# A change to a kernel

A Trainium2 kernel in raw Bass. Each change is traced through the code before it is run; then its result is given, and at the end why.

## The inputs

From the reference program:

~~~python
kernel_name = 'mk_flamingo_gated_d2_seqx_r4_3fc0b2'
~~~

The reference program's inputs, by name, type and shape:

~~~text
x: float32 [8, 112, 256]
ctx_1024: float32 [8, 375, 256]
mask_BxS_ik0: int32 [8, 112]
mask_BxS_ff1: float32 [8, 112]
mask_BxS2_ik0: int32 [8, 375]
g_xattn: float32 [2]
g_ffn: float32 [2]
L0_xattn_wq: float32 [256, 256]
L0_xattn_wk: float32 [256, 256]
L0_xattn_wv: float32 [256, 256]
L0_xattn_wo: float32 [256, 256]
L0_xattn_bq: float32 [256]
L0_xattn_bk: float32 [256]
L0_xattn_bv: float32 [256]
L0_xattn_bo: float32 [256]
L0_ffn_W: float32 [8, 256, 256]
L0_ffn_b: float32 [8, 256]
L0_ffn_Wg: float32 [8, 256]
L0_ffn_bg: float32 [8]
L1_xattn_Ws: float32 [256, 256]
L1_xattn_W: float32 [256, 256]
L1_xattn_w: float32 [256, 1]
L1_xattn_b: float32 [1, 256]
L1_xattn_Wcw: float32 [1, 256]
L1_xattn_bcw: float32 [1]
L1_xattn_Wcb: float32 [1, 256]
L1_xattn_bcb: float32 [1]
L1_ffn_mosa_router_w: float32 [256, 8]
L1_ffn_mosa_wqkv: float32 [256, 8, 192]
L1_ffn_mosa_wo: float32 [512, 256]
L1_ffn_dense_wqkv: float32 [256, 8, 192]
L1_ffn_dense_wo: float32 [512, 256]
~~~

## The kernel

This version passes the check below. Parts that the changes do not touch are left out, as marked.

~~~python
import concourse.bass as bass
from concourse import mybir
from contextlib import ExitStack
F32 = mybir.dt.float32
I32 = mybir.dt.int32
U32 = mybir.dt.uint32
ALU = mybir.AluOpType
ACT = mybir.ActivationFunctionType
AX_X = mybir.AxisListType.X
B, T, D = 8, 112, 256
TC = 375
DC = D // 128
PAIRS = B // 2
KT = 125
NKT = TC // KT
H0, DH0, PAD0 = 16, 16, 32
NE = 8
NH, HP = 8, 64
ROT = 32
KSEL = T // 8
CH = 16
NCH = -(-TC // CH)
TCP = NCH * CH
FRONT = TCP - TC
TCS = TCP + CH
NPAIRS = B * NCH // 2
NSTEPS = 2 * NPAIRS
SEG = 8
POOL_ROWS = 5
RING = 4
LOWEST = -3.4028234663852886e38
MASKED = -1e30
CONST = {}
# ... lines 34 to 38 left out
NCONST = _at
class Attention:
# ... lines 41 to 57 left out
    def tile(self, g):
        return self.score_sb[0:T, g % RING, 0:self.nh * self.keys]
    def heads(self, g):
        return self.tile(g).rearrange("p (h k) -> p h k", h=self.nh)
    def tensor(self, pe, i, scores, values, after):
        n = self.nh * self.nkt
        def do_scores(g):
            pe.wait_ge(self.scores_taken[g % 2], i * (self.tiles // 2) + g // 2)
            scores(g, self.score_ps[g % 2]).then_inc(self.scores_full, 1)
        def do_transposes(g):
            pe.wait_ge(self.probs_ready, i * self.tiles + g + 1)
            pe.wait_ge(self.probsT_taken[g % 2], i * (self.tiles // 2) + g // 2)
            for j in range(n):
                last = pe.transpose(self.probsT_ps[g % 2][0:self.kt, j * T:(j + 1) * T],
                                    self.tile(g)[:, j * self.kt:(j + 1) * self.kt], self.ident[0:T, 0:T])
            last.then_inc(self.probsT_full[g % RING], 1)
# ... lines 74 to 82 left out
    def vector(self, dve, i, mask, after):
        def first(g):
            dve.wait_ge(self.scores_full, i * self.tiles + g + 1)
            dve.wait_ge(self.probsT_full[g % RING], i * (self.tiles // RING) + g // RING)
            ps = self.score_ps[g % 2][0:T, 0:self.nh * self.keys].rearrange("p (h k) -> p h k", h=self.nh)
            dve.tensor_tensor(self.heads(g), ps, mask(g), ALU.add).then_inc(self.scores_taken[g % 2], 1)
            dve.wait_ge(self.scores_taken[g % 2], i * (self.tiles // 2) + g // 2 + 1)
            dve.tensor_reduce(self.max_sb[0:T, g % RING, 0:self.nh], self.heads(g), AX_X, ALU.max)\
               .then_inc(self.max_ready, 1)
        def second(g):
            dve.wait_ge(self.exp_ready, i * self.tiles + g + 1)
            dve.tensor_reduce(self.sum_sb[0:T, g % RING, 0:self.nh], self.heads(g), AX_X, ALU.add)\
               .then_inc(self.sum_ready, 1)
            dve.wait_ge(self.sum_ready, i * self.tiles + g + 1)
            dve.reciprocal(self.recip_sb[0:T, g % RING, 0:self.nh], self.sum_sb[0:T, g % RING, 0:self.nh])\
               .then_inc(self.recip_ready, 1)
# ... lines 99 to 106 left out
        def shift(g):
            before(g)
            pool.wait_ge(self.max_ready, i * self.tiles + g + 1)
            m = self.max_sb[0:T, g % RING, 0:self.nh].unsqueeze(2).to_broadcast([T, self.nh, self.keys])
            pool.tensor_tensor(self.heads(g), self.heads(g), m, ALU.subtract).then_inc(self.shifted, 1)
        def divide(g):
            pool.wait_ge(self.recip_ready, i * self.tiles + g + 1)
            r = self.recip_sb[0:T, g % RING, 0:self.nh].unsqueeze(2).to_broadcast([T, self.nh, self.keys])
            pool.tensor_tensor(self.heads(g), self.heads(g), r, ALU.mult).then_inc(self.probs_ready, 1)
# ... lines 116 to 122 left out
    def scalar(self, act, i, after):
        def exp(g):
            act.wait_ge(self.shifted, i * self.tiles + g + 1)
            act.activation(self.tile(g), self.tile(g), ACT.Exp, scale=self.scale).then_inc(self.exp_ready, 1)
        def take(g):
            act.wait_ge(self.probsT_full[g % RING], i * (self.tiles // RING) + g // RING + 1)
            act.wait_ge(self.values_done[g % 2], i * (self.tiles // 2) + g // 2)
            cols = self.nh * self.nkt * T
            act.activation(self.probsT_sb[g % 2][0:self.kt, 0:cols], self.probsT_ps[g % 2][0:self.kt, 0:cols],
                           ACT.Copy).then_inc(self.probsT_taken[g % 2], 1)
        for g in range(RING):
            exp(g)
# ... lines 135 to 139 left out
class Chain:
    def __init__(self, eng, sem, i, per, scratch=None):
        self.eng, self.sem, self.base, self.per, self.n, self.scratch = eng, sem, i * per, per, 0, scratch
    def __call__(self, ins, carry=False):
        self.n += 1
        ins.then_inc(self.sem, 1)
        self.eng.wait_ge(self.sem, self.base + self.n)
        if carry:
            self.eng.memset(self.scratch, 0.0)
    def end(self):
        assert self.n == self.per, (self.n, self.per)
def flamingo_kernel(nc, a, out):
    ctx = ExitStack()
    with ctx:
        scope = [ctx]
        def sb(name, shape, dt=F32):
            return scope[-1].enter_context(nc.sbuf_tensor(name, shape, dt))
        def stage_buffers():
            scope.append(ExitStack())
        def end_stage_buffers():
            scope.pop().close()
        sems = {}
        def sem(name):
            if name not in sems:
                sems[name] = ctx.enter_context(nc.semaphore(name))
            return sems[name]
        X = sb("X", [T, B, D])
        XN = [sb(f"XN{u}", [T, D]) for u in range(2)]
# ... lines 168 to 170 left out
        XT = [sb(f"XT{u}", [128, DC, T]) for u in range(2)]
        CT = [sb(f"CT{u}", [128, DC, TC]) for u in range(2)]
# ... lines 173 to 175 left out
        scratch = sb("scratch", [T, 1])
        var_eps = sb("var_eps", [T, 2, 2])
        ps = [ctx.enter_context(nc.psum_tensor(f"bank{n}", [128, 512], F32)) for n in range(8)]
        def const(name, rows=128):
            lo, hi = CONST[name]
            return consts[0:rows, lo:hi]
# ... lines 182 to 202 left out
        G = [sb(f"G{u}", [T, NE]) for u in range(2)]
        GT = [sb(f"GT{u}", [NE, T]) for u in range(2)]
        Y = sb("Y", [T, D])
# ... lines 206 to 214 left out
        XNA = sb("XNA", [T, B, D])
        live = sb("live", [1, 4, B, NCH])
        span = sb("span", [1, 8, B])
        steps_of = sb("steps_of", [1, 2, NSTEPS], I32)
        pairs_of = sb("pairs_of", [1, 2], I32)
        wqkv1 = sb("wqkv1", [128, DC, 3 * NH * HP])
        wo1 = sb("wo1", [128, 4, D])
# ... lines 222 to 233 left out
        KBD = [sb(f"KBD{u}", [128, H0 * KT]) for u in range(2)]
        V0 = [sb(f"V0{u}", [128, NKT, H0, PAD0]) for u in range(2)]
        MB = [sb(f"MB{u}", [T, TC]) for u in range(2)]
        O0 = sb("O0", [128, 4 * T])
        QBD = [sb(f"QBD{s}", [128, T]) for s in range(2)]
        end_stage_buffers()
        stage_buffers()
        FT = sb("FT", [128, DC, B * T])
        TT = sb("TT", [128, DC, B * TCS])
        H = [sb(f"H{v}", [128, DC, CH, T]) for v in range(2)]
        R = [sb(f"R{v}", [128, 4 * T]) for v in range(2)]
        RHO = sb("RHO", [T, B * TCS])
        weighed = [sb(f"weighed{u}", [T, 2, TC]) for u in range(2)]
        W = [sb(f"W{u}", [T, D]) for u in range(2)]
        soft = sb("soft", [T, 7, B])
        E = [sb(f"E{u}", [T, TC]) for u in range(2)]
# ... lines 250 to 253 left out
        RA = sb("RA", [T, 2, NH, ROT])
        RB = sb("RB", [T, 2, NH, ROT])
# ... lines 256 to 259 left out
        SC = sb("SC", [NH, B, T])
# ... lines 261 to 263 left out
        IDX = sb("IDX", [NH, B, KSEL])
        VAL = sb("VAL", [NH, B, KSEL])
        BD = sb("BD", [NH, NH, T])
        POSC = sb("POSC", [T, NH])
        GATE = sb("GATE", [T, NH])
        POSB = sb("POSB", [T, NH, T])
        OH = sb("OH", [T, NH, B, KSEL])
        OHB = sb("OHB", [T, B, NH, KSEL])
        MM = sb("MM", [T, NH, T])
        XG = sb("XG", [128, DC, NH, B, KSEL])
        CS = sb("CS", [T, NH, 2 * ROT])
        POSN = sb("POSN", [T, B])
        Z = sb("Z", [T, NH, D])
        Z2 = sb("Z2", [T, B, D])
        OHR = [sb(f"OHR{u}", [T, T]) for u in range(2)]
# ... lines 279 to 304 left out
        def link(dve, ins):
            steps["n"] += 1
            ins.then_inc(dve_step, 1)
            dve.wait_ge(dve_step, steps["n"])
        def layer_norm(dve, pair, n, taken):
            for u in range(2):
                dve.bn_stats(bn[:, u, :], X[:, bass.ds(2 * pair + u, 1), :]).then_inc(ln_step, 1)
            dve.wait_ge(ln_step, n * 4 + 2)
            dve.memset(scratch[:, :], 0.0)
# ... lines 314 to 322 left out
        def layer_norm_root(pool, n):
            pool.wait_ge(stats_ready, n + 1)
            pool.tensor_tensor(rstd[:, :], var_eps[:, 0, :], var_eps[:, 1, :], ALU.pow).then_inc(rstd_ready, 1)
        def transpose_xn(pe, b, n, u, bank, full):
            pe.wait_ge(xn_ready, n + 1)
            for c in range(DC):
                last = pe.transpose(bank[:, c * T:(c + 1) * T], XN[u][:, c * 128:(c + 1) * 128], ident[0:T, 0:T])
            last.then_inc(full, 1)
        def cross0(nkt):
# ... lines 332 to 338 left out
            AT, BT = 1 + kturns, 1 + nkt
# ... lines 340 to 346 left out
            def sync(sp):
                for u in range(2):
                    sp.dma_start(CT[u][:, :, :], a["ctxT"][:, :, u * TC:(u + 1) * TC]).then_inc(ctx0_in[u], 16)
                with sp.Fori(1, PAIRS) as i:
                    for u in range(2):
                        sp.wait_ge(b_full, (i - 1) * (2 * BT) + (u + 1) * BT)
                        sp.dma_start(CT[u][:, :, :], a["ctxT"][:, :, bass.ds((2 * i + u) * TC, TC)])\
                          .then_inc(ctx0_in[u], 16)
            def tensor(pe):
                with pe.Fori(0, PAIRS) as i:
                    for u in range(2):
                        b = 2 * i + u
                        at, bt = i * (2 * AT) + u * AT, i * (2 * BT) + u * BT
                        pe.wait_ge(a_taken, at)
                        transpose_xn(pe, b, b, u, ps[0], a_full)
                        pe.wait_ge(a_taken, at + 1)
                        pe.wait_ge(b_taken, bt)
                        for e in range(DC):
# ... lines 365 to 369 left out
                        for k in range(kturns):
                            pe.wait_ge(a_taken, at + 1 + k)
                            es = range(DC) if nkt == 1 else [k]
                            for j, e in enumerate(es):
# ... lines 374 to 413 left out
                    def after(g):
                        u, j = g // per, g % per
                        if j == per - 1:
                            b = 2 * i + u
                            pe.wait_ge(o_taken, b + 1)
                            pe.wait_ge(y_taken, b)
                            for q in range(4):
                                pe.matmul(ps[3][0:T, 0:D], O0[:, q * T:(q + 1) * T], wo0[:, q, :],
                                          start=(q == 0), stop=False)
                            pe.matmul(ps[3][0:T, 0:D], const("ones")[0:1, 0:T], bo0[:, :], start=False, stop=True)\
                              .then_inc(y_full, 1)
                    att.tensor(pe, i, scores, values, after)
            def scalar(act):
                with act.Fori(0, PAIRS) as i:
                    for u in range(2):
                        at = i * (2 * AT) + u * AT
                        act.wait_ge(a_full, at + 1)
                        act.activation(XT[u][:, :, :].rearrange("p c t -> p (c t)"), ps[0][:, 0:DC * T], ACT.Copy)\
                           .then_inc(a_taken, 1)
                        for k in range(kturns):
                            act.wait_ge(a_full, at + 2 + k)
                            es = range(DC) if nkt == 1 else [k]
                            for j, e in enumerate(es):
# ... lines 437 to 439 left out
                    def after(g):
                        if g % per == per - 1:
                            b = 2 * i + g // per
                            act.wait_ge(att.values_done[g % 2], i * (tiles // 2) + g // 2 + 1)
                            act.wait_ge(y_full, b)
                            act.activation(O0[:, :], ps[2][:, 0:4 * T], ACT.Copy).then_inc(o_taken, 1)
                    att.scalar(act, i, after)
            def vector(dve):
                with dve.Fori(0, PAIRS) as i:
# ... lines 449 to 465 left out
                    def mask(g):
                        if g % per == 0:
                            dve.wait_ge(mask_ready, 2 * i + g // per + 1)
                        return MB[g // per][:, 0:keys].unsqueeze(1).to_broadcast([T, nh, keys])
                    def after(g):
                        if g % per == per - 1:
                            b = 2 * i + g // per
                            dve.wait_ge(y_full, b + 1)
                            xb = X[:, bass.ds(b, 1), :].rearrange("p o d -> p (o d)")
                            dve.scalar_tensor_tensor(xb, ps[3][0:T, 0:D], tanh_gates[:, 0:1], xb,
                                                     ALU.mult, ALU.add).then_inc(y_taken, 1)
                        if g == per - 1:
                            layer_norm(dve, (i + 1) & (PAIRS - 1), i + 1,
                                       lambda: dve.wait_ge(a_full, i * (2 * AT) + AT + 1))
                    att.vector(dve, i, mask, after)
            def gpsimd(pool):
# ... lines 482 to 492 left out
                    def before(g):
                        if nkt == 1:
                            return
                        u, head = g // per, g % per
                        if head == 0:
                            pool.wait_ge(b_taken, i * (2 * BT) + u * BT + 1)
                        pool.wait_ge(att.scores_taken[g % 2], i * (tiles // 2) + g // 2)
                        pool.tensor_tensor(QBD[g % 2][:, :], QT0[u][:, head // 8, :],
                                           const("headmask")[:, head % 8:head % 8 + 1].to_broadcast([128, T]), ALU.mult)\
                            .then_inc(qbd_ready, 1)
                    def after(g):
                        if g == per - 1:
                            layer_norm_root(pool, i + 1)
# ... lines 506 to 544 left out
        def experts_scalar(act):
            with act.Fori(0, PAIRS) as i:
# ... lines 547 to 554 left out
                for u in range(2):
                    b = 2 * i + u
                    act.wait_ge(m_gt_full, b + 1)
                    act.activation(GT[u][:, :], ps[6][0:NE, 0:T], ACT.Copy).then_inc(m_gt_taken, 1)
        def experts_vector(dve):
            dve.wait_ge(consts_in, 16)
            with dve.Fori(0, PAIRS) as i:
                chain = Chain(dve, m_step, i, 2 * 7 + 2 * 5, scratch[:, :])
                for u in range(2):
# ... lines 564 to 566 left out
                    dve.wait_ge(m_logit_taken, b + 1)
                    dve.tensor_reduce(router[:, 0, 0:1], logit[:, :], AX_X, ALU.max, negate=True).then_inc(m_neg_max, 1)
                    dve.wait_ge(m_exp, b + 1)
                    chain(dve.reciprocal(router[:, 0, 2:3], router[:, 0, 1:2]))
# ... lines 571 to 578 left out
                    dve.wait_ge(m_gates, b + 1)
                layer_norm(dve, (i + 1) & (PAIRS - 1), PAIRS + i + 1, lambda: dve.wait_ge(m_a_full, 2 * i + 2))
                for u in range(2):
                    b = 2 * i + u
# ... lines 583 to 602 left out
        def experts_gpsimd(pool):
            with pool.Fori(0, PAIRS) as i:
                layer_norm_root(pool, PAIRS + i + 1)
# ... lines 606 to 613 left out
        c_added_v, c_added_p = sem("c_added_v"), sem("c_added_p")
        c_tanh = sem("c_tanh")
        c_dotted = sem("c_dotted")
        c_r_taken = sem("c_r_taken")
        c_rT_full = sem("c_rT_full")
        c_rho = sem("c_rho")
# ... lines 620 to 625 left out
        steps_set = sem("steps_set")
        def prepare_steps(dve):
# ... lines 628 to 634 left out
            for part in range(B // DC):
                link(dve, dve.tensor_copy(padded[:, :, FRONT:TCP], qmask_i[0:1, DC * part:DC * (part + 1), :]))
                link(dve, dve.tensor_reduce(live[:, 0, DC * part:DC * (part + 1), :],
                                            padded.rearrange("p b (c k) -> p b c k", k=CH), AX_X, ALU.max,
                                            apply_absolute_value=True))
            link(dve, dve.tensor_scalar(live[:, 1, :, :], live[:, 0, :, :], 0.0, None, ALU.is_gt))
            link(dve, dve.tensor_scalar(live[:, 2, 0, :], key, -1.0, float(NCH), ALU.mult, ALU.add))
# ... lines 642 to 650 left out
                                             ALU.mult, ALU.add))
            link(dve, dve.tensor_tensor(span[:, 4, :], span[:, 5, :], span[:, 3, :], ALU.subtract))
            link(dve, dve.tensor_tensor(span[:, 0, :], span[:, 2, :], span[:, 4, :], ALU.subtract))
            link(dve, dve.tensor_scalar(span[:, 0, :], span[:, 0, :], float(CH), None, ALU.mult))
            link(dve, dve.tensor_scalar(span[:, 1, :], index[:, 0:B], float(TCS), None, ALU.mult))
            link(dve, dve.tensor_tensor(span[:, 6, :], span[:, 0, :], span[:, 1, :], ALU.add))
            link(dve, dve.tensor_copy(span[:, 7, 0:1], span[:, 6, 0:1]))
            link(dve, dve.tensor_tensor(span[:, 7, 1:B], span[:, 6, 1:B], span[:, 6, 0:B - 1], ALU.subtract))
            started = free[:, 0:B * NSTEPS].rearrange("p (b s) -> p b s", b=B)
            link(dve, dve.tensor_tensor(started, index[:, 0:NSTEPS].unsqueeze(1).to_broadcast([1, B, NSTEPS]),
                                        span[:, 4, :].unsqueeze(2).to_broadcast([1, B, NSTEPS]), ALU.is_ge))
            total = free[:, B * NSTEPS:(B + 1) * NSTEPS]
            link(dve, dve.tensor_reduce(total, started.rearrange("p b s -> p s b"), AX_X, ALU.add))
            link(dve, dve.tensor_scalar(steps_of[:, 1, :], total, float(T), -float(T), ALU.mult, ALU.add))
            link(dve, dve.tensor_tensor(started, started, span[:, 7, :].unsqueeze(2).to_broadcast([1, B, NSTEPS]),
                                        ALU.mult))
            link(dve, dve.tensor_reduce(total, started.rearrange("p b s -> p s b"), AX_X, ALU.add))
            link(dve, dve.scalar_tensor_tensor(steps_of[:, 0, :], index[:, 0:NSTEPS], float(CH), total,
                                               ALU.mult, ALU.add))
            link(dve, dve.tensor_scalar(total[:, 0:NPAIRS], index[:, 0:NPAIRS], 2.0, span[:, 5, B - 1:B],
                                        ALU.mult, ALU.is_lt))
            link(dve, dve.tensor_reduce(span[:, 0, 0:1], total[:, 0:NPAIRS], AX_X, ALU.add))
            link(dve, dve.tensor_copy(pairs_of[:, 0:1], span[:, 0, 0:1]))
            dve.tensor_scalar(pairs_of[:, 1:2], span[:, 0, 0:1], -1.0, 0.0, ALU.add, ALU.max).then_inc(steps_set, 1)
            dve.wait_ge(steps_set, 1)
            dve.wait_ge(weights_c_in, 16 * 6)
            for e in range(DC):
# ... lines 678 to 682 left out
            ins.then_inc(reps_ready, 1)
        def steps_loop(eng, pair, last=None):
            pairs = eng.value_load(pairs_of[0:1, 0:1], min_val=0, max_val=NPAIRS)
            with eng.If(pairs > 0):
                pair(0, True)
            with eng.Fori(0, NPAIRS // SEG) as g:
                with eng.If(pairs > g * SEG + 1):
                    with eng.Fori(0, SEG) as k:
                        with eng.If(pairs > g * SEG + k + 1):
                            pair((g * SEG + k + 1).with_bounds(min_val=1, max_val=NPAIRS - 1), False)
            if last is not None:
                final = eng.value_load(pairs_of[0:1, 1:2], min_val=0, max_val=NPAIRS - 1)
                with eng.If(pairs > 0):
                    last(final + 1)
        def step_at(eng, table, j, v):
            return eng.value_load(steps_of[0:1, table, bass.ds(2 * j + v, 1)],
                                  min_val=0, max_val=(B * TCS - CH, (B - 1) * T)[table])
        def additive_sync(sp):
            sp.wait_ge(x_updated, B)
            for u in range(2):
                sp.dma_start(CT[u][:, :, :], a["ctxT"][:, :, u * TC:(u + 1) * TC]).then_inc(ctx1_in[u], 16)
            with sp.Fori(1, PAIRS) as i:
                for u in range(2):
                    sp.wait_ge(c_t_full, 4 * (i - 1) + 2 * u + 2)
                    sp.dma_start(CT[u][:, :, :], a["ctxT"][:, :, bass.ds((2 * i + u) * TC, TC)]).then_inc(ctx1_in[u], 16)
            for u in range(2):
                sp.wait_ge(c_t_full, 4 * (PAIRS - 1) + 2 * u + 2)
                sp.dma_start(CT[u][:, :, :], a["ctxT"][:, :, u * TC:(u + 1) * TC]).then_inc(ctx1_in[u], 16)
            with sp.Fori(1, PAIRS) as i:
                for u in range(2):
                    sp.wait_ge(c_ctx_used, 2 * (i - 1) + u + 1)
                    sp.dma_start(CT[u][:, :, :], a["ctxT"][:, :, bass.ds((2 * i + u) * TC, TC)]).then_inc(ctx1_in[u], 16)
        def additive_tensor(pe):
            pe.wait_ge(weights_c_in, 16 * 6)
# ... lines 717 to 737 left out
            pe.wait_ge(reps_ready, 1)
            pe.wait_ge(steps_set, 1)
            def back(j, v):
                pe.wait_ge(c_r_taken, 2 * j + v - 1)
                for k in range(4):
                    last = pe.transpose(ps[6 + v][0:T, k * 128:(k + 1) * 128], R[v][:, k * T:(k + 1) * T], ident)
                last.then_inc(c_rT_full, 1)
            def pair(j, first):
                for v in range(2):
                    if not first:
                        back(j, v)
                    for e in range(DC):
                        pe.wait_ge(c_tanh, 4 * j + 2 * v + e + 1)
                        for q in range(4):
                            last = pe.matmul(ps[4 + v][32 * q:32 * q + 32, 0:4 * T], w1_rep[:, e, :],
                                             H[v][:, e, 4 * q:4 * q + 4, :].rearrange("p k t -> p (k t)"),
                                             start=(e == 0), stop=(e == DC - 1))
                        last.then_inc(c_dotted, 1)
            steps_loop(pe, pair, lambda pairs: (back(pairs, 0), back(pairs, 1)))
            pe.wait_ge(c_f_taken, B)
# ... lines 758 to 768 left out
        def additive_scalar(act):
            act.wait_ge(c_padded, 3)
            act.wait_ge(steps_set, 1)
            with act.Fori(0, PAIRS) as i:
                for u in range(2):
# ... lines 774 to 776 left out
                       .then_inc(c_a_taken, 1)
                    for e in range(DC):
                        act.wait_ge(c_t_full, 2 * b + 1 + e)
                        act.activation(TT[:, e, bass.ds(b * TCS + FRONT, TC)], ps[2 + e][:, 0:TC], ACT.Copy)\
                           .then_inc(c_t_taken[e], 1)
            def pair(j, first):
                for v in range(2):
                    for e in range(DC):
                        act.wait_ge(c_added_v, 4 * j + 2 * v + e + 1)
                        act.wait_ge(c_added_p, 4 * j + 2 * v + e + 1)
                        h = H[v][:, e, :, :].rearrange("p k t -> p (k t)")
                        act.activation(h, h, ACT.Tanh).then_inc(c_tanh, 1)
            steps_loop(act, pair)
            act.wait_ge(c_neg_max, 1)
            with act.Fori(0, PAIRS) as i:
                for u in range(2):
                    b = 2 * i + u
                    act.wait_ge(c_wb_taken[u], i)
                    act.activation(E[u][:, :], RHO[:, bass.ds(b * TCS + FRONT, TC)], ACT.Exp, bias=soft[:, 0, bass.ds(b, 1)],
                                   accum_out=soft[:, 1, bass.ds(b, 1)]).then_inc(c_exp, 1)
            act.wait_ge(c_shares, 1)
            for k in range(2):
                act.activation(soft[:, 5 + k, :], soft[:, 3 + k, :], ACT.Tanh, bias=bcwb[:, k:k + 1]).then_inc(c_ws, 1)
        def add_halves(eng, j, first, v, rows, done):
            at, fat = step_at(eng, 0, j, v), step_at(eng, 1, j, v)
            lo, n = rows
            for e in range(DC):
                if not first:
                    eng.wait_ge(c_dotted, 4 * j + 2 * v + e - 3)
                t = TT[:, e, bass.ds(at + lo, n)].unsqueeze(2).to_broadcast([128, n, T])
                f = FT[:, e, bass.ds(fat, T)].unsqueeze(1).to_broadcast([128, n, T])
                eng.tensor_tensor(H[v][:, e, lo:lo + n, :], t, f, ALU.add).then_inc(done, 1)
            return at
        def additive_vector(dve):
            dve.wait_ge(c_padded, 3)
            def project(i, end):
                for u in range(2):
                    b = 2 * i + u
                    dve.tensor_scalar(RHO[:, bass.ds(b * TCS + FRONT, TC)],
                                      qmask_i[:, bass.ds(b, 1), :].rearrange("p o k -> p (o k)"),
                                      -MASKED, MASKED, ALU.mult, ALU.add).then_inc(c_penalty, 1)
                    dve.wait_ge(c_f_full, b + 1)
                    for e in range(DC):
                        last = dve.tensor_scalar(FT[:, e, bass.ds(b * T, T)], ps[1][:, e * T:(e + 1) * T], bf1[:, e:e + 1],
                                                 None, ALU.add)
                    last.then_inc(c_f_taken, 1)
                if not end:
                    layer_norm(dve, i + 1, 2 * PAIRS + i + 1,
                               lambda: (dve.wait_ge(c_a_full, 2 * i + 2), dve.wait_ge(c_kept, 2 * i + 2)))
            with dve.Fori(0, PAIRS - 1) as i:
                project(i, False)
            project(PAIRS - 1, True)
            dve.wait_ge(c_f_taken, B)
            dve.wait_ge(c_penalty, B)
            for e in range(DC):
                dve.wait_ge(c_t_taken[e], B)
            def take(j, v):
                dve.wait_ge(c_dotted, 4 * j + 2 * v - 2)
                dve.tensor_copy(R[v][:, :], ps[4 + v][:, 0:4 * T]).then_inc(c_r_taken, 1)
            def keep(j, v):
                at = step_at(dve, 0, j - 1, v)
                r = RHO[:, bass.ds(at, CH)].rearrange("p (q k) -> p k q", q=4)
                dve.wait_ge(c_rT_full, 2 * j + v - 1)
                dve.tensor_tensor(r, ps[6 + v][0:T, :].rearrange("p (k q r) -> p k q r", k=4, q=4)[:, :, :, 0],
                                  r, ALU.add).then_inc(c_rho, 1)
            def pair(j, first):
                for v in range(2):
                    if not first:
                        take(j, v)
                    add_halves(dve, j, first, v, (0, CH - POOL_ROWS), c_added_v)
                    if not first:
                        keep(j, v)
            def end(pairs):
                for v in range(2):
                    take(pairs, v)
                for v in range(2):
                    keep(pairs, v)
            steps_loop(dve, pair, end)
            pairs = dve.value_load(pairs_of[0:1, 0:1], min_val=0, max_val=NPAIRS)
            dve.wait_ge(c_rho, 2 * pairs)
            rho = RHO[:, :].rearrange("p (b k) -> p b k", b=B)[:, :, FRONT:TCP]
            dve.tensor_reduce(soft[:, 0, :], rho, AX_X, ALU.max, negate=True).then_inc(c_neg_max, 1)
            with dve.Fori(0, PAIRS) as i:
                for u in range(2):
# ... lines 861 to 867 left out
                for u in range(2):
                    dve.wait_ge(c_wb_taken[u], i + 1)
                dve.tensor_copy(soft[:, 3:5, bass.ds(2 * i, 2)].rearrange("p k u -> p u k"), share[:, :, :])                   .then_inc(c_shared, 1)
                dve.wait_ge(c_shared, i + 1)
            chain = Chain(dve, c_step, 0, 1)
# ... lines 873 to 890 left out
            update(0)
            layer_norm(dve, 0, 3 * PAIRS, lambda: dve.wait_ge(c_a_full, B))
            with dve.Fori(1, PAIRS) as i:
                update(i)
        def additive_gpsimd(pool):
# ... lines 896 to 899 left out
            def keep_xn(i):
                for u in range(2):
                    b = 2 * i + u
                    pool.wait_ge(xn_ready, 4 * PAIRS + b + 1)
                    pool.tensor_copy(XNA[:, bass.ds(b, 1), :].rearrange("p o d -> p (o d)"), XN[u][:, :]).then_inc(c_kept, 1)
# ... lines 905 to 908 left out
            pool.wait_ge(c_f_taken, B)
            for e in range(DC):
                pool.wait_ge(c_t_taken[e], B)
            steps_loop(pool, lambda j, first: [add_halves(pool, j, first, v, (CH - POOL_ROWS, POOL_ROWS), c_added_p)
                                               for v in range(2)])
            layer_norm_root(pool, 3 * PAIRS)
        PER1 = 2
        dense = Attention(sem, "d", att_bufs, 2 * PER1, 4, T, T, HP ** -0.5)
# ... lines 917 to 923 left out
        d_y_full = sem("d_y_full")
        def rotate(eng, qk, cos, sin, step, base, done):
            h = ROT // 2
            ins = eng.tensor_tensor(RA[:, :, :, :], qk[:, :, :, 0:ROT], cos, ALU.mult)
            ins.then_inc(step, 1)
            for r in range(2):
                eng.tensor_tensor(RB[:, :, :, r * h:(r + 1) * h], qk[:, :, :, (1 - r) * h:(2 - r) * h],
                                  sin[:, :, :, r * h:(r + 1) * h], ALU.mult).then_inc(step, 1)
            eng.wait_ge(step, base + 3)
            eng.tensor_tensor(qk[:, :, :, 0:ROT], RA[:, :, :, :], RB[:, :, :, :], ALU.add).then_inc(done, 1)
        def transpose_qk(pe, qk, full, taken, at):
            for k in range(2):
                pe.wait_ge(taken, at + k)
                for q in range(4):
                    last = pe.transpose(ps[0][:, q * T:(q + 1) * T],
                                        qk[:, k, 2 * q:2 * q + 2, :].rearrange("p h d -> p (h d)"), ident[0:T, 0:T])
                last.then_inc(full, 1)
        def take_qk(act, qt, kbd, full, taken, at):
            act.wait_ge(full, at + 1)
            act.activation(qt[:, :, :].rearrange("p q t -> p (q t)"), ps[0][:, 0:4 * T], ACT.Copy).then_inc(taken, 1)
            act.wait_ge(full, at + 2)
            for k in range(2):
                last = act.activation(kbd[64 * k:64 * k + 64, :, k * T:(k + 1) * T],
                                      ps[0][64 * k:64 * k + 64, 0:4 * T].rearrange("p (q t) -> p q t", q=4), ACT.Copy)
            last.then_inc(taken, 1)
        def pair_scores(pe, bank, qt, kbd, first, n):
            for k in range(n):
                last = pe.matmul(bank[0:T, k * 2 * T:(k + 1) * 2 * T], qt[:, first + k, :], kbd[:, first + k, :],
                                 start=True, stop=True)
            return last
        def pair_values(pe, v, probsT, first, n):
            for k in range(n):
                head = first + k
                r = 64 * (head % 2)
                last = pe.matmul(ps[3][r:r + 64, (head // 2) * T:(head // 2 + 1) * T], v[:, head * HP:(head + 1) * HP],
                                 probsT[0:T, k * T:(k + 1) * T], start=True, stop=True)
            return last
# ... lines 961 to 986 left out
                def scores(g, bank):
                    u, j = g // PER1, g % PER1
                    if j == 0:
                        pe.wait_ge(d_a_taken, 3 * (2 * i + u) + 3)
                    return pair_scores(pe, bank, QT1[u], KBD1[u], 2 * j, 2)
                def values(g, probsT):
                    u, j = g // PER1, g % PER1
                    if j == 0:
                        pe.wait_ge(d_o_taken, 2 * i + u)
                    return pair_values(pe, V1[u], probsT, 4 * j, 4)
                def after(g):
                    u, j = g // PER1, g % PER1
                    if j == PER1 - 1:
                        b = 2 * i + u
                        pe.wait_ge(d_o_taken, b + 1)
                        pe.wait_ge(x_updated, 3 * B + b)
                        pe.wait_ge(d_v_taken, 4 * i + 4)
                        for q in range(4):
                            last = pe.matmul(ps[2][0:T, 0:D], O1[:, q * T:(q + 1) * T], wo1[:, q, :],
                                             start=(q == 0), stop=(q == 3))
                        last.then_inc(d_y_full, 1)
                dense.tensor(pe, i, scores, values, after)
        def dense_scalar(act):
            act.wait_ge(d_zeroed, 2)
            with act.Fori(0, PAIRS) as i:
# ... lines 1012 to 1021 left out
                def after(g):
                    if g % PER1 == PER1 - 1:
                        b = 2 * i + g // PER1
                        act.wait_ge(dense.values_done[g % 2], i * PER1 + g // 2 + 1)
                        act.wait_ge(d_y_full, b)
                        act.activation(O1[:, :], ps[3][:, 0:4 * T], ACT.Copy).then_inc(d_o_taken, 1)
                dense.scalar(act, i, after)
        def dense_vector(dve):
            with dve.Fori(0, PAIRS) as i:
# ... lines 1031 to 1037 left out
                def mask(g):
                    return const("causal", T).unsqueeze(1).to_broadcast([T, 4, T])
                def after(g):
                    if g % PER1 == PER1 - 1:
                        b = 2 * i + g // PER1
                        dve.wait_ge(d_y_full, b + 1)
                        xb = X[:, bass.ds(b, 1), :].rearrange("p o d -> p (o d)")
                        dve.scalar_tensor_tensor(xb, ps[2][0:T, 0:D], tanh_gates[:, 3:4], xb, ALU.mult, ALU.add)\
                           .then_inc(x_updated, 1)
                    if g == 0:
                        layer_norm(dve, (i + 1) & (PAIRS - 1), 3 * PAIRS + i + 1,
                                   lambda: (dve.wait_ge(d_a_full, 6 * i + 6), dve.wait_ge(d_kept, 2 * i + 2)))
                dense.vector(dve, i, mask, after)
        def dense_gpsimd(pool):
# ... lines 1052 to 1063 left out
                def after(g):
                    if g == 0:
                        layer_norm_root(pool, 3 * PAIRS + i + 1)
# ... lines 1067 to 1085 left out
        z_rows = nc.dram_tensor("z_rows", (T, NH, D), F32, kind="Internal").ap()
        def mosa_sync(sp):
            sp.wait_ge(o_z_taken, NH)
            sp.dma_start(z_rows, Z[:, :, :]).then_inc(o_z_out, 16)
            sp.wait_ge(o_z_out, 16)
            by_head = z_rows.rearrange("(b j) n d -> n j b d", b=B)
            for n in range(NH):
                sp.dma_start(Z2[n * KSEL:(n + 1) * KSEL, :, :], by_head[n]).then_inc(o_z_in, 16)
            with sp.Fori(0, B) as b:
                sp.wait_ge(x_updated, 4 * B + b + 1)
                sp.dma_start(out[bass.ds(b, 1), :, :].rearrange("o t d -> t (o d)"),
                             X[:, bass.ds(b, 1), :].rearrange("p o d -> p (o d)")).then_inc(stored, 16)
            sp.wait_ge(stored, 16 * B)
# ... lines 1099 to 1196 left out
            def each(step):
                for b in range(B):
                    last = step(b)
                chain(last)
# ... lines 1201 to 1252 left out
        def mosa_gpsimd(pool):
            pool.wait_ge(o_cs_taken, 1)
            pool.wait_ge(o_qkv_taken, 4)
            cos = CS[:, :, 0:ROT].unsqueeze(1).to_broadcast([T, 2, NH, ROT])
            sin = CS[:, :, ROT:2 * ROT].unsqueeze(1).to_broadcast([T, 2, NH, ROT])
            rotate(pool, QK1[0][:, :, :, :], cos, sin, o_rope_step, 0, o_roped)
            mosa.gpsimd(pool, PAIRS, lambda g: None, lambda g: None)
        narrow, wide = cross0(1), cross0(NKT)
        SYNC, PE_, ACT_, DVE_, POOL_ = range(5)
        def cross0_on(eng, which):
            eng.wait_ge(wide_set, 1)
            flag = eng.value_load(wide_i[0:1, 0:1], min_val=0, max_val=2)
            with eng.If(flag == 0):
                narrow[which](eng)
            with eng.Else():
                wide[which](eng)
# ... lines 1269 to 1312 left out
        def _(act):
            act.wait_ge(small_in, 32)
            act.activation(tanh_gates[:, :], gates[:, :], ACT.Tanh).then_inc(tanh_ready, 1)
            act.wait_ge(weights0_in, 16 * 7)
            cross0_on(act, ACT_)
            experts_scalar(act)
            additive_scalar(act)
            dense_scalar(act)
            mosa_scalar(act)
# ... lines 1322 to 1346 left out
        def _(pool):
            pool.memset(zeros[:, :], 0.0)
            for u in range(2):
                last = pool.memset(V0[u][:, :, :, :], 0.0)
            last.then_inc(zeroed, 1)
            layer_norm_root(pool, 0)
            pool.wait_ge(consts_in, 16)
            cross0_on(pool, POOL_)
            experts_gpsimd(pool)
            additive_gpsimd(pool)
            dense_gpsimd(pool)
            mosa_gpsimd(pool)
# ... lines 1359 to 1361 left out
    def rows(w):
        return np.ascontiguousarray(w.reshape(w.shape[0] // 128, 128, -1).transpose(1, 0, 2))
# ... lines 1364 to 1400 left out
    def put(name, v):
        lo, hi = CONST[name]
        c[:v.shape[0], lo:hi] = v
# ... lines 1404 to 1421 left out
def kernel(**inputs):
# ... lines 1423 to 1427 left out
    for name, v in layout(inputs).items():
        v = np.ascontiguousarray(v)
        arrays["in_" + name] = v
        args[name] = nc.dram_tensor("in_" + name, v.shape, mybir.dt.from_np(v.dtype), kind="ExternalInput").ap()
    out = nc.dram_tensor("out", (B, T, D), F32, kind="ExternalOutput").ap()
# ... lines 1433 to 1436 left out
~~~

## The check

Each version is built for the chip and then run in the instruction-level simulator with its race detector on. The run must end, and the outputs must be finite and agree with the reference within bounds. A version can fail by a data race, a semaphore race, a deadlock, NaN or inf, wrong values, a read of memory that it has not written, or a refusal by the build. The simulator fills memory that was never written with NaN and refuses most reads of bytes that still belong to an earlier tile. The race detector takes semaphore waits and drains, with what follows from them, as order. Queue order serves between TensorE's matmuls and transposes, except in the row-tile case below; on another engine it does not order a compute instruction's write after an earlier compute instruction's read, whatever the distance. It also counts as data races, when nothing orders them, two engines on one PSUM bank and 32-partition quadrant, reads included; two matmuls from different row tiles of one tiling mode into one bank and quadrant; and two Pool instructions in which different Q7 cores both read or both write the same 16 partitions, the cores being counted from each operand's start partition. A wait on an engine's compute instruction covers its earlier compute instructions. Most reads of SBUF or PSUM bytes last written under another tensor's name are refused, padding included.

## Change 1, to the kernel above

~~~diff
--- before.py
+++ after.py
@@ -19,14 +19,12 @@
 ROT = 32
 KSEL = T // 8
 CH = 16
-NCH = -(-TC // CH)
-TCP = NCH * CH
+NCH = -(-TC // (2 * CH))
+TCP = NCH * 2 * CH
 FRONT = TCP - TC
-TCS = TCP + CH
-NPAIRS = B * NCH // 2
-NSTEPS = 2 * NPAIRS
+NPAIRS = B * NCH
 SEG = 8
-POOL_ROWS = 5
+POOL_ROWS = 6
 RING = 4
 LOWEST = -3.4028234663852886e38
 MASKED = -1e30
@@ -215,7 +213,7 @@
         XNA = sb("XNA", [T, B, D])
         live = sb("live", [1, 4, B, NCH])
         span = sb("span", [1, 8, B])
-        steps_of = sb("steps_of", [1, 2, NSTEPS], I32)
+        steps_of = sb("steps_of", [1, 2, NPAIRS], I32)
         pairs_of = sb("pairs_of", [1, 2], I32)
         wqkv1 = sb("wqkv1", [128, DC, 3 * NH * HP])
         wo1 = sb("wo1", [128, 4, D])
@@ -239,10 +237,10 @@
         end_stage_buffers()
         stage_buffers()
         FT = sb("FT", [128, DC, B * T])
-        TT = sb("TT", [128, DC, B * TCS])
+        TT = sb("TT", [128, DC, B * TCP])
         H = [sb(f"H{v}", [128, DC, CH, T]) for v in range(2)]
         R = [sb(f"R{v}", [128, 4 * T]) for v in range(2)]
-        RHO = sb("RHO", [T, B * TCS])
+        RHO = sb("RHO", [T, B * TCP])
         weighed = [sb(f"weighed{u}", [T, 2, TC]) for u in range(2)]
         W = [sb(f"W{u}", [T, D]) for u in range(2)]
         soft = sb("soft", [T, 7, B])
@@ -635,7 +633,7 @@
             for part in range(B // DC):
                 link(dve, dve.tensor_copy(padded[:, :, FRONT:TCP], qmask_i[0:1, DC * part:DC * (part + 1), :]))
                 link(dve, dve.tensor_reduce(live[:, 0, DC * part:DC * (part + 1), :],
-                                            padded.rearrange("p b (c k) -> p b c k", k=CH), AX_X, ALU.max,
+                                            padded.rearrange("p b (c k) -> p b c k", k=2 * CH), AX_X, ALU.max,
                                             apply_absolute_value=True))
             link(dve, dve.tensor_scalar(live[:, 1, :, :], live[:, 0, :, :], 0.0, None, ALU.is_gt))
             link(dve, dve.tensor_scalar(live[:, 2, 0, :], key, -1.0, float(NCH), ALU.mult, ALU.add))
@@ -651,27 +649,24 @@
                                              ALU.mult, ALU.add))
             link(dve, dve.tensor_tensor(span[:, 4, :], span[:, 5, :], span[:, 3, :], ALU.subtract))
             link(dve, dve.tensor_tensor(span[:, 0, :], span[:, 2, :], span[:, 4, :], ALU.subtract))
-            link(dve, dve.tensor_scalar(span[:, 0, :], span[:, 0, :], float(CH), None, ALU.mult))
-            link(dve, dve.tensor_scalar(span[:, 1, :], index[:, 0:B], float(TCS), None, ALU.mult))
+            link(dve, dve.tensor_scalar(span[:, 0, :], span[:, 0, :], 2.0 * CH, None, ALU.mult))
+            link(dve, dve.tensor_scalar(span[:, 1, :], index[:, 0:B], float(TCP), None, ALU.mult))
             link(dve, dve.tensor_tensor(span[:, 6, :], span[:, 0, :], span[:, 1, :], ALU.add))
             link(dve, dve.tensor_copy(span[:, 7, 0:1], span[:, 6, 0:1]))
             link(dve, dve.tensor_tensor(span[:, 7, 1:B], span[:, 6, 1:B], span[:, 6, 0:B - 1], ALU.subtract))
-            started = free[:, 0:B * NSTEPS].rearrange("p (b s) -> p b s", b=B)
-            link(dve, dve.tensor_tensor(started, index[:, 0:NSTEPS].unsqueeze(1).to_broadcast([1, B, NSTEPS]),
-                                        span[:, 4, :].unsqueeze(2).to_broadcast([1, B, NSTEPS]), ALU.is_ge))
-            total = free[:, B * NSTEPS:(B + 1) * NSTEPS]
+            started = free[:, 0:B * NPAIRS].rearrange("p (b s) -> p b s", b=B)
+            link(dve, dve.tensor_tensor(started, index[:, 0:NPAIRS].unsqueeze(1).to_broadcast([1, B, NPAIRS]),
+                                        span[:, 4, :].unsqueeze(2).to_broadcast([1, B, NPAIRS]), ALU.is_ge))
+            total = free[:, B * NPAIRS:(B + 1) * NPAIRS]
             link(dve, dve.tensor_reduce(total, started.rearrange("p b s -> p s b"), AX_X, ALU.add))
             link(dve, dve.tensor_scalar(steps_of[:, 1, :], total, float(T), -float(T), ALU.mult, ALU.add))
-            link(dve, dve.tensor_tensor(started, started, span[:, 7, :].unsqueeze(2).to_broadcast([1, B, NSTEPS]),
+            link(dve, dve.tensor_tensor(started, started, span[:, 7, :].unsqueeze(2).to_broadcast([1, B, NPAIRS]),
                                         ALU.mult))
             link(dve, dve.tensor_reduce(total, started.rearrange("p b s -> p s b"), AX_X, ALU.add))
-            link(dve, dve.scalar_tensor_tensor(steps_of[:, 0, :], index[:, 0:NSTEPS], float(CH), total,
+            link(dve, dve.scalar_tensor_tensor(steps_of[:, 0, :], index[:, 0:NPAIRS], 2.0 * CH, total,
                                                ALU.mult, ALU.add))
-            link(dve, dve.tensor_scalar(total[:, 0:NPAIRS], index[:, 0:NPAIRS], 2.0, span[:, 5, B - 1:B],
-                                        ALU.mult, ALU.is_lt))
-            link(dve, dve.tensor_reduce(span[:, 0, 0:1], total[:, 0:NPAIRS], AX_X, ALU.add))
-            link(dve, dve.tensor_copy(pairs_of[:, 0:1], span[:, 0, 0:1]))
-            dve.tensor_scalar(pairs_of[:, 1:2], span[:, 0, 0:1], -1.0, 0.0, ALU.add, ALU.max).then_inc(steps_set, 1)
+            link(dve, dve.tensor_copy(pairs_of[:, 0:1], span[:, 5, B - 1:B]))
+            dve.tensor_scalar(pairs_of[:, 1:2], span[:, 5, B - 1:B], -1.0, 0.0, ALU.add, ALU.max).then_inc(steps_set, 1)
             dve.wait_ge(steps_set, 1)
             dve.wait_ge(weights_c_in, 16 * 6)
             for e in range(DC):
@@ -694,9 +689,9 @@
                 final = eng.value_load(pairs_of[0:1, 1:2], min_val=0, max_val=NPAIRS - 1)
                 with eng.If(pairs > 0):
                     last(final + 1)
-        def step_at(eng, table, j, v):
-            return eng.value_load(steps_of[0:1, table, bass.ds(2 * j + v, 1)],
-                                  min_val=0, max_val=(B * TCS - CH, (B - 1) * T)[table])
+        def pair_at(eng, table, j):
+            return eng.value_load(steps_of[0:1, table, bass.ds(j, 1)],
+                                  min_val=0, max_val=(B * TCP - 2 * CH, (B - 1) * T)[table])
         def additive_sync(sp):
             sp.wait_ge(x_updated, B)
             for u in range(2):
@@ -739,6 +734,7 @@
             pe.wait_ge(steps_set, 1)
             def back(j, v):
                 pe.wait_ge(c_r_taken, 2 * j + v - 1)
+                pe.wait_ge(c_rho, 2 * j + v - 1)
                 for k in range(4):
                     last = pe.transpose(ps[6 + v][0:T, k * 128:(k + 1) * 128], R[v][:, k * T:(k + 1) * T], ident)
                 last.then_inc(c_rT_full, 1)
@@ -777,42 +773,46 @@
                        .then_inc(c_a_taken, 1)
                     for e in range(DC):
                         act.wait_ge(c_t_full, 2 * b + 1 + e)
-                        act.activation(TT[:, e, bass.ds(b * TCS + FRONT, TC)], ps[2 + e][:, 0:TC], ACT.Copy)\
+                        act.activation(TT[:, e, bass.ds(b * TCP + FRONT, TC)], ps[2 + e][:, 0:TC], ACT.Copy)\
                            .then_inc(c_t_taken[e], 1)
+            def take(j, v):
+                act.wait_ge(c_dotted, 4 * j + 2 * v - 2)
+                act.activation(R[v][:, :], ps[4 + v][:, 0:4 * T], ACT.Copy).then_inc(c_r_taken, 1)
             def pair(j, first):
                 for v in range(2):
+                    if not first:
+                        take(j, v)
                     for e in range(DC):
                         act.wait_ge(c_added_v, 4 * j + 2 * v + e + 1)
                         act.wait_ge(c_added_p, 4 * j + 2 * v + e + 1)
                         h = H[v][:, e, :, :].rearrange("p k t -> p (k t)")
                         act.activation(h, h, ACT.Tanh).then_inc(c_tanh, 1)
-            steps_loop(act, pair)
+            steps_loop(act, pair, lambda pairs: (take(pairs, 0), take(pairs, 1)))
             act.wait_ge(c_neg_max, 1)
             with act.Fori(0, PAIRS) as i:
                 for u in range(2):
                     b = 2 * i + u
                     act.wait_ge(c_wb_taken[u], i)
-                    act.activation(E[u][:, :], RHO[:, bass.ds(b * TCS + FRONT, TC)], ACT.Exp, bias=soft[:, 0, bass.ds(b, 1)],
+                    act.activation(E[u][:, :], RHO[:, bass.ds(b * TCP + FRONT, TC)], ACT.Exp, bias=soft[:, 0, bass.ds(b, 1)],
                                    accum_out=soft[:, 1, bass.ds(b, 1)]).then_inc(c_exp, 1)
             act.wait_ge(c_shares, 1)
             for k in range(2):
                 act.activation(soft[:, 5 + k, :], soft[:, 3 + k, :], ACT.Tanh, bias=bcwb[:, k:k + 1]).then_inc(c_ws, 1)
-        def add_halves(eng, j, first, v, rows, done):
-            at, fat = step_at(eng, 0, j, v), step_at(eng, 1, j, v)
-            lo, n = rows
-            for e in range(DC):
-                if not first:
-                    eng.wait_ge(c_dotted, 4 * j + 2 * v + e - 3)
-                t = TT[:, e, bass.ds(at + lo, n)].unsqueeze(2).to_broadcast([128, n, T])
-                f = FT[:, e, bass.ds(fat, T)].unsqueeze(1).to_broadcast([128, n, T])
-                eng.tensor_tensor(H[v][:, e, lo:lo + n, :], t, f, ALU.add).then_inc(done, 1)
-            return at
+        def add_halves(eng, j, first, lo, n, done):
+            at, features = pair_at(eng, 0, j), pair_at(eng, 1, j)
+            for v in range(2):
+                for e in range(DC):
+                    if not first:
+                        eng.wait_ge(c_dotted, 4 * j + 2 * v + e - 3)
+                    t = TT[:, e, bass.ds(at + v * CH + lo, n)].unsqueeze(2).to_broadcast([128, n, T])
+                    f = FT[:, e, bass.ds(features, T)].unsqueeze(1).to_broadcast([128, n, T])
+                    eng.tensor_tensor(H[v][:, e, lo:lo + n, :], t, f, ALU.add).then_inc(done, 1)
         def additive_vector(dve):
             dve.wait_ge(c_padded, 3)
             def project(i, end):
                 for u in range(2):
                     b = 2 * i + u
-                    dve.tensor_scalar(RHO[:, bass.ds(b * TCS + FRONT, TC)],
+                    dve.tensor_scalar(RHO[:, bass.ds(b * TCP + FRONT, TC)],
                                       qmask_i[:, bass.ds(b, 1), :].rearrange("p o k -> p (o k)"),
                                       -MASKED, MASKED, ALU.mult, ALU.add).then_inc(c_penalty, 1)
                     dve.wait_ge(c_f_full, b + 1)
@@ -830,30 +830,21 @@
             dve.wait_ge(c_penalty, B)
             for e in range(DC):
                 dve.wait_ge(c_t_taken[e], B)
-            def take(j, v):
-                dve.wait_ge(c_dotted, 4 * j + 2 * v - 2)
-                dve.tensor_copy(R[v][:, :], ps[4 + v][:, 0:4 * T]).then_inc(c_r_taken, 1)
-            def keep(j, v):
-                at = step_at(dve, 0, j - 1, v)
-                r = RHO[:, bass.ds(at, CH)].rearrange("p (q k) -> p k q", q=4)
-                dve.wait_ge(c_rT_full, 2 * j + v - 1)
-                dve.tensor_tensor(r, ps[6 + v][0:T, :].rearrange("p (k q r) -> p k q r", k=4, q=4)[:, :, :, 0],
-                                  r, ALU.add).then_inc(c_rho, 1)
+            dve.memset(scratch[:, :], 0.0).then_inc(c_rho, 2)
+            def keep(j):
+                at = pair_at(dve, 0, j - 1)
+                for v in range(2):
+                    r = RHO[:, bass.ds(at + v * CH, CH)].rearrange("p (q k) -> p k q", q=4)
+                    dve.wait_ge(c_rT_full, 2 * j + v - 1)
+                    dve.tensor_tensor(r, ps[6 + v][0:T, :].rearrange("p (k q r) -> p k q r", k=4, q=4)[:, :, :, 0],
+                                      r, ALU.add).then_inc(c_rho, 1)
             def pair(j, first):
-                for v in range(2):
-                    if not first:
-                        take(j, v)
-                    add_halves(dve, j, first, v, (0, CH - POOL_ROWS), c_added_v)
-                    if not first:
-                        keep(j, v)
-            def end(pairs):
-                for v in range(2):
-                    take(pairs, v)
-                for v in range(2):
-                    keep(pairs, v)
-            steps_loop(dve, pair, end)
+                add_halves(dve, j, first, 0, CH - POOL_ROWS, c_added_v)
+                if not first:
+                    keep(j)
+            steps_loop(dve, pair, keep)
             pairs = dve.value_load(pairs_of[0:1, 0:1], min_val=0, max_val=NPAIRS)
-            dve.wait_ge(c_rho, 2 * pairs)
+            dve.wait_ge(c_rho, 2 * pairs + 2)
             rho = RHO[:, :].rearrange("p (b k) -> p b k", b=B)[:, :, FRONT:TCP]
             dve.tensor_reduce(soft[:, 0, :], rho, AX_X, ALU.max, negate=True).then_inc(c_neg_max, 1)
             with dve.Fori(0, PAIRS) as i:
@@ -909,8 +900,7 @@
             pool.wait_ge(c_f_taken, B)
             for e in range(DC):
                 pool.wait_ge(c_t_taken[e], B)
-            steps_loop(pool, lambda j, first: [add_halves(pool, j, first, v, (CH - POOL_ROWS, POOL_ROWS), c_added_p)
-                                               for v in range(2)])
+            steps_loop(pool, lambda j, first: add_halves(pool, j, first, CH - POOL_ROWS, POOL_ROWS, c_added_p))
             layer_norm_root(pool, 3 * PAIRS)
         PER1 = 2
         dense = Attention(sem, "d", att_bufs, 2 * PER1, 4, T, T, HP ** -0.5)
~~~

### Trace

1. The hunks in order:
- Constants: NCH = 12, TCP = 384, FRONT = 9, NPAIRS = 96, POOL_ROWS = 6. TCS and NSTEPS go.
- `steps_of` holds 96 entries per table.
- `TT` and `RHO` have a batch pitch of 384 instead of 400.
- `prepare_steps`: chunks of 32, an offset built from TCP, and pair counts taken from `span[:, 5, B-1:B]`.
- `step_at` becomes `pair_at`.
- `back` gains a wait on `c_rho`.
- ScalarE: `take` (bank 4+v to `R[v]`, `c_r_taken`) moves here, with a `last` call.
- `add_halves` loops over v and loads its offsets once.
- VectorE: a memset adds 2 to `c_rho`, `keep(j)` covers both v, and the final wait becomes `2 * pairs + 2`.
- Pool calls the new `add_halves`.

2. Constants. ceil(375/32) = 12, so TCP = 384 and FRONT = 9. Before, NCH was 24, with TCP again 384, FRONT 9 and NPAIRS 8*24/2 = 96. SEG = 8 divides 96 into 12 groups. The `steps_loop` bounds are therefore unchanged. TT shrinks per partition by 2*8*16*4 = 1024 bytes and RHO by 512, so no space question arises. The lines that define `free`, `padded`, `index`, `key` and the three `c_padded` increments are left out, so the pad fill cannot be inspected.

3. Table contents. `padded` is rearranged with k=32, giving c = 384/32 = 12, which matches `live[..., NCH]`. The offset of a batch is 32*(first − start) + 384*b in `span[:, 6]`. `steps_of[:, 0]` adds 32*s, so pair s inside batch b sits at 384*b + 32*(first + s − start). For a fully live input, pair 0 gives 0, pair 12 gives 384, and pair 95 gives 7*384 + 11*32 = 3040. The declared maximum is 8*384 − 32 = 3040. Table 1 gives T*(number started − 1), which for pair 95 is 784 = 7*112. Every window stays in its own batch, so one feature offset serves both halves.

4. Does the pair count lose its rounding? Before, steps of 16 were counted and halved upward. Now `span[:, 5, B-1:B]` counts pairs of 32 directly, since `live` has 12 chunks per batch. `pairs_of[1]` is max(pairs−1, 0), so `final + 1` equals pairs. The copy to `pairs_of[0]` goes through `link`, and the last write carries `steps_set`. `span` row 5 was consumed by an earlier linked instruction, so it is complete.

5. Bounds and rows. The largest TT index is 3040 + 16 + 10 + 6 = 3072 = B*TCP, exactly the end. VectorE writes H rows 0..9 and Pool rows 10..15, which are disjoint and cover 16. RHO uses at + 16 + 16 = 3072, also the end. Both engines read and write SBUF there, which is legal.

6. H reuse. `add_halves` waits for `c_dotted` at 4j+2v+e−3. After pair j−1, half v, chunk e, the tensor queue has made 4(j−1)+2v+e+1 increments, the same number. For j=1, v=0, e=0 that is 1; for j=1, v=1, e=1 it is 4. The matmul that read the old H[v] chunk is therefore done.

7. `take` on ScalarE, j=1: v=0 waits `c_dotted` >= 2 and v=1 waits >= 4, each being the second e of its bank. Reading bank 4+v then follows its writer. Does the tensor queue overwrite bank 4 during that copy? Its next matmul there waits `c_tanh` >= 4j+1. That tanh is issued on ScalarE after `take(j, 0)`, and a wait on an engine's compute instruction covers its earlier compute instructions. The same holds for v=1 with 4j+3. At the end no further dot follows in this loop.

8. R reuse. `take(2, 0)` writes `R[0]` after `c_dotted` >= 6. The matmul giving 6 follows the transposes of `back(1, 0)` on the tensor queue; the Trainium skill's TensorE page says MATMULs complete in program order. The old readers are done. `back(2, 0)` waits `c_r_taken` >= 3, which is the third take. All increments of `c_r_taken` now come from ScalarE.

9. Banks 6 and 7. The old code had take and keep both on VectorE, so `c_r_taken` covered the previous keep. That link is now gone. The question is whether `back(j, v)` can overwrite bank 6+v while `keep(j-1)` reads it. The new line is `pe.wait_ge(c_rho, 2 * j + v - 1)`. The memset leaves 2. `keep(1)` makes 3 and 4, `keep(2)` makes 5 and 6. `back(1,0)` waits 1 and `back(1,1)` waits 2, both met by the memset. `back(2,0)` waits 3, which is `keep(1)` v=0; `back(2,1)` waits 4, v=1. For j=50: 99, and keep(49) v=0 gives 2+96+1 = 99. The order is exact. The memset also puts VectorE's earlier reads of those banks before the first back.

10. Is the start credit a semaphore race? Only VectorE increments `c_rho`, in sequence; thresholds 1 and 2 can be met only by the one memset. The final wait `2 * pairs + 2` equals the total, with pairs = 0 giving 2. An increment of 2 is unusual: the Trainium skill's overview of key constraints says compute semaphores increment by 1. That is stated beside the DMA rule of 16, and no printed line shows the builder's view of 2. It remains a small build risk.

11. The memset itself. `scratch` is a [112, 1] dummy that printed code only clears from VectorE. The wait `dve.wait_ge(c_f_taken, B)` precedes it and covers the last layer norm's clearing; the wait on `c_rho` after the loop covers the new one. No printed line reads scratch.

12. Deadlock, pair 1. VectorE and Pool add after `c_dotted` 1..4, which come from pair 0 and need nothing from keep. ScalarE takes v=0, then does tanh v=0 once the adds arrive, then takes v=1. The tensor queue runs `back(1,0)` (rho 1), dots v=0, `back(1,1)` (rho 2), dots v=1. VectorE then keeps at `c_rT_full` 1 and 2. Pair 2: the adds wait dots 5..8 of pair 1, which need `back(1,1)` only. `back(2,0)` needs `keep(1)`, already issued before the adds of pair 2. No cycle forms in the middle. Last: ScalarE `take(p, v)`, tensor `back(p, v)` waiting rho 2p−1 and 2p from `keep(p-1)`, then VectorE `keep(p)`. All are reachable; p=1 uses the memset credit.

13. RHO. `keep` reads and writes its window in one instruction. Windows of successive pairs are disjoint blocks of 16, so no keep depends on another. The first read follows `c_penalty` >= B and `c_padded` >= 3. The index map q*4+k matches H rows 4q..4q+3. The reduction view splits at b=B with 384 columns and starts at FRONT, and `E` reads b*384+9 for 375 columns, matching project's writes.

14. After the loop, the tensor lines following `c_f_taken` are left out. The softmax chain runs `c_rho`, then `c_neg_max`, then `c_exp`. Through `c_rT_full` and `c_r_taken`, `c_neg_max` also follows ScalarE's last bank 4 and 5 reads. ScalarE waits `steps_set` before `value_load` in `steps_loop`, including the new `last` load.

15. Weighing. The riskiest new access is the transpose into bank 6+v now that take has left VectorE, closed by `pe.wait_ge(c_rho, 2 * j + v - 1)` with its start credit of 2. Bank 4+v is closed by `c_tanh`, and R by `c_dotted`. What stays open is the unseen pad fill and the increment of 2. No printed fault was found, so the forecast is a pass.

Verdict before the run: it passes the check (chance of passing: 84 in 100).

### Result

The version passed the check.

## Why change 1 passed

A near version failed with a data race:

~~~text
PsumBankConflict: PSUM bank conflict (core 0): PE WRITE(bank6) and the earlier DVE READ(bank6) both use PSUM bank 6, partitions 0-31, and nothing orders them: the earlier instruction is DVE instruction #522 and engine PE is only synchronized with DVE instructions through #521.
Prior Instruction I-3970 : DVE TensorTensor out=[dt.float32@RHO_set:R[DVE_tmp_3973][[3072, 112], [1, 4], [4, 4]]] in=[dt.float32@bank6_set:[[512, 112], [32, 16]], dt.float32@RHO_set:R[DVE_tmp_3973][[3072, 112], [1, 4], [4, 4]]] op=AluOpType.add  update:S[c_rho]++1
[cut]
~~~

From that version to this one:

~~~diff
--- before.py
+++ after.py
@@ -735,4 +735,5 @@
             def back(j, v):
                 pe.wait_ge(c_r_taken, 2 * j + v - 1)
+                pe.wait_ge(c_rho, 2 * j + v - 1)
                 for k in range(4):
                     last = pe.transpose(ps[6 + v][0:T, k * 128:(k + 1) * 128], R[v][:, k * T:(k + 1) * T], ident)
@@ -830,4 +831,5 @@
             for e in range(DC):
                 dve.wait_ge(c_t_taken[e], B)
+            dve.memset(scratch[:, :], 0.0).then_inc(c_rho, 2)
             def keep(j):
                 at = pair_at(dve, 0, j - 1)
@@ -843,5 +845,5 @@
             steps_loop(dve, pair, keep)
             pairs = dve.value_load(pairs_of[0:1, 0:1], min_val=0, max_val=NPAIRS)
-            dve.wait_ge(c_rho, 2 * pairs)
+            dve.wait_ge(c_rho, 2 * pairs + 2)
             rho = RHO[:, :].rearrange("p (b k) -> p b k", b=B)[:, :, FRONT:TCP]
             dve.tensor_reduce(soft[:, 0, :], rho, AX_X, ALU.max, negate=True).then_inc(c_neg_max, 1)
~~~

The deciding rule is the checker's: two engines on one PSUM bank and quadrant must be ordered. The Trainium skill's PSUM page calls the same overlap a hardware error.

Moving `take` to ScalarE made this easy to break. In the passing kernel before the change, `take` and `keep` shared VectorE, so the `c_r_taken` increment for pair j+1 came after `keep(j, v)`. Now `c_r_taken` comes from ScalarE, and nothing in the increment that `back(j+1, 0)` waits for implies that `keep(j)` has read bank 6.

The near version lacked `pe.wait_ge(c_rho, 2 * j + v - 1)`. Its message names a PE write to bank 6 against DVE #522, a `tensor_tensor` updating `c_rho`, with PE synchronized only through #521. That fits the code: PE's `c_tanh` waits for pair j reach VectorE's adds, and `keep(j)` is issued just after them. The PE instruction is not named; likely it is the transpose of `back(j+1, 0)`.

With the wait, `back(2, 0)` needs `c_rho` 3: 2 from the memset, 1 from `keep(1)` at v=0. `back(2, 1)` needs 4. The credit meets thresholds 1 and 2 before any keep exists, so pair 1 does not hang. `dve.wait_ge(c_rho, 2 * pairs + 2)` keeps the final count exact.

The trace in hindsight. The forecast was right. Step 9 decided it: the lost VectorE order, and the `c_rho` count, for example 2+96+1 = 99 at j=50, recounted.

Step 12 has one false phrase: dots 5..8 "need `back(1,1)` only". They also wait `c_tanh` 5..8 and so pair 1's adds. These still need nothing from `keep(1)`, so the conclusion that no cycle forms stands.

Step 10's doubt about the increment of 2 is settled for build and simulator. The skill says compute semaphores increment by 1; chip behaviour was not run. Steps 2 and 14 rested in part on left-out lines, the pad fill and the tail of `additive_tensor`; the pass covers both in the simulator.

To carry over. When a PSUM evacuation moves to another engine, check whether its semaphore had also ordered a later read on the old engine before a bank's next write, and count any new wait with its starting credit through first, middle and last trips.
